# A change to a kernel

A Trainium2 kernel in raw Bass. Each change is traced through the code before it is run; then its result is given, and at the end why.

## The inputs

From the reference program:

~~~python
kernel_name = 'mk_recurrent_d2_jaxref_r8_2d42fd'
~~~

The reference program's inputs, by name, type and shape:

~~~text
L0_attn_in_features: float32 [8, 256, 128]
L0_attn_w_q: float32 [1024, 128]
L0_attn_w_k: float32 [1024, 128]
L0_attn_w_v: float32 [1024, 128]
L0_attn_w_o: float32 [128, 1024]
L0_ffn_wi: float32 [512, 128]
L0_ffn_bi: float32 [512]
L0_ffn_wo: float32 [128, 512]
L0_ffn_bo: float32 [128]
L0_ffn_lora_A: float32 [8, 16, 128]
L0_ffn_lora_B: float32 [8, 512, 16]
L0_ffn_gate_w: float32 [8, 128]
L0_ffn_gate_b: float32 [8]
L1_attn_Wq: float32 [256, 128]
L1_attn_Wk: float32 [256, 128]
L1_attn_Wv: float32 [256, 128]
L1_attn_Wo: float32 [128, 256]
L1_attn_lq1: float32 [16, 8]
L1_attn_lk1: float32 [16, 8]
L1_attn_lq2: float32 [16, 8]
L1_attn_lk2: float32 [16, 8]
L1_attn_rms_scale: float32 [16]
L1_ffn_Wr: float32 [128, 32]
L1_ffn_br: float32 [32]
L1_ffn_Wg_s: float32 [128, 64]
L1_ffn_bg_s: float32 [64]
L1_ffn_Wu_s: float32 [128, 64]
L1_ffn_bu_s: float32 [64]
L1_ffn_Wd_s: float32 [64, 128]
L1_ffn_bd_s: float32 [128]
L1_ffn_Wg: float32 [32, 128, 64]
L1_ffn_bg: float32 [32, 64]
L1_ffn_Wu: float32 [32, 128, 64]
L1_ffn_bu: float32 [32, 64]
L1_ffn_Wd: float32 [32, 64, 128]
L1_ffn_bd: float32 [32, 128]
~~~

## The kernel

This version passes the check below. Parts that the changes do not touch are left out, as marked.

~~~python
from contextlib import ExitStack
import numpy as np
import concourse.bass as bass
from concourse import mybir
ALU = mybir.AluOpType
ACT = mybir.ActivationFunctionType
F32 = mybir.dt.float32
BF16 = mybir.dt.bfloat16
U32 = mybir.dt.uint32
AX = mybir.AxisListType.X
P = 128
D = 128
BATCHES, SEQ = 8, 256
CHUNK = 512
CB = CHUNK // SEQ
TILES = CHUNK // P
CHUNKS = BATCHES * SEQ // CHUNK
EPS = 1e-5
MASKED = -1e30
OT = 1024 // P
E0, R0 = 8, 16
FB = 512 // P
SCALE0 = 1.0 / 32.0
HEADS, DH = 16, 8
HC = 2 * HEADS
DV = 2 * DH
HR = 3
VW1 = 32
SCALE1 = 1.0 / float(np.sqrt(DH))
NEG_ROW = 96
KROWS = NEG_ROW + 3
LAM0 = 0.8
GROUPS = 4
GH = HEADS // GROUPS
GHC = 2 * GH
E1, INNER = 32, 64
PAIRS = E1 // 2
TOPK = 8
MAX_UNITS = 3 * GROUPS
RING = {"turn0": 1, "keys0": 1, "inner0": 1, "scores0": 1, "picks0": 1, "probs0": 1, "out0": 1, "turn1": 1,
        "router1": 1, "queries1": 1, "keys1": 1, "values1": 1, "max": 1, "score": 3,
        **{f"hidden{h}": 1 for h in range(FB // 2)}}
MOE_AHEAD = 5
def order(text):
    steps = [tuple(int(x) if x.isdigit() else x for x in token.split("/")) for token in text.split()]
    alone = ("begin", "keep", "end", "fin", "setup", "stored")
    return [("front", *s) if len(s) == 1 and s[0] not in alone else s for s in steps]
def units(steps):
    out = []
    for s in steps:
        name = s[1] if s[0] == "front" else s[0]
        for n in range(RING.get(name, 0)):
            out.append((*s, n) if name == "score" else s)
    return out
OPENING = order("""
# ... lines 56 to 59 left out
ROUND = order("""
# ... lines 61 to 69 left out
LAST = order("""
# ... lines 71 to 74 left out
    values/1/2 back/1/2 moe/16 values/1/3 back/1/3 norm/1 moe/17 turn/1 moe/18 end fin
""")
assert len(units(OPENING)) % 2 == 0 and len(units(ROUND)) % 2 == 0
N_WEIGHTS = 13 + 4 + 1 + 4 + P // DV
N_CONSTS = 9
WB_IN = 32 * PAIRS // 4
QK_IN = 16 * 2 * 3
N_SETUP_VEC = 7
OPEN_LINKS = 42
ROUND_LINKS = 78
def build(nc, t):
    with ExitStack() as ctx:
        def sb(name, shape, dt=F32):
            return ctx.enter_context(nc.sbuf_tensor(name, shape, dt))
        def sem(name):
            return ctx.enter_context(nc.semaphore(name))
        pairs = [ctx.enter_context(nc.psum_tensor(f"scores{n}", [P, 2, 512], F32)) for n in range(2)]
        single = [ctx.enter_context(nc.psum_tensor(f"bank{n}", [P, 512], F32)) for n in range(4, 8)]
        bank = [pairs[0][:, 0, :], pairs[0][:, 1, :], pairs[1][:, 0, :], pairs[1][:, 1, :]] + [s[:, :] for s in single]
        ident = sb("ident", [P, P])
        identb = sb("identb", [P, P], BF16)
        mask_q = sb("mask_q", [P, 4, P], BF16)
        twos_row = sb("twos_row", [1, P])
        minus_half = sb("minus_half", [P, HC])
        zero = sb("zero", [P, TILES])
        waited = sb("waited", [P, 8])
# ... lines 101 to 166 left out
        xn1 = tmp0
        xnt1n = sb("xnt1n", [P, CHUNK])
        xnt1 = sb("xnt1", [P, CHUNK])
        rlog = sb("rlog", [P, TILES, E1])
        rexp = sb("rexp", [P, TILES, E1])
# ... lines 172 to 174 left out
        wsum = sb("wsum", [P, TILES])
        wtok = sb("wtok", [P, TILES, E1])
        wt = sb("wt", [E1, CHUNK])
        wb = sb("wb", [P, 2, 2, CHUNK])
        qkf = sb("qkf", [P, 4, CHUNK])
        parts = sb("parts", [P, 3, 4, CHUNK], BF16)
        qa = sb("qa", [KROWS, HC, SEQ], BF16)
        ka = sb("ka", [KROWS, HC, SEQ], BF16)
        v1 = sb("v1", [P, TILES, HEADS, VW1])
        nmax1 = sb("nmax1", [P, TILES, HC])
        mres = sb("mres", [P, TILES, HC])
        mparts = sb("mparts", [P, TILES, 3, HC], BF16)
        mrows = sb("mrows", [3 * HC, CHUNK], BF16)
        pkb = sb("pkb", [P, GHC * (SEQ + P)])
        pk = [parts[:, :, :, :].rearrange("p a f t -> p (a f t)").bitcast(F32), pkb[:, :]]
        pk0 = [r[:, 0:GHC * SEQ].rearrange("p (h q) -> p h q", q=SEQ) for r in pk]
        pk1 = [r[:, GHC * SEQ:GHC * (SEQ + P)].rearrange("p (h q) -> p h q", q=P) for r in pk]
        ot = sb("ot", [P, 2, SEQ])
        rl1 = sb("rl1", [P, 2, 2, GH])
        o12 = sb("o12", [P, 2, 2, GH, DV])
        oc = sb("oc", [P, TILES, HEADS * DV])
        osq = sb("osq", [P, 2, HEADS * DV])
        oms = sb("oms", [P, 2, HEADS])
        orms = sb("orms", [P, 2, HEADS])
        on = sb("on", [P, 2, HEADS * DV])
        oct_ = sb("oct", [P, 2, CHUNK])
        gt = sb("gt", [P, 2, CHUNK])
# ... lines 202 to 215 left out
        s_rooms = sem("rooms")
# ... lines 217 to 224 left out
        s_var0 = sem("var0")
        s_rstd0 = sem("rstd0")
# ... lines 227 to 281 left out
        s_mp_done = sem("mp_done")
        s_mrow_ps = sem("mrow_ps")
        s_mrow_sb = sem("mrow_sb")
        s_mrow_in = sem("mrow_in")
# ... lines 286 to 317 left out
        PER = dict(x_in=16, var0=1, rstd0=1, xn0=TILES, xnt_ps=1, xnt_sb=1, yk_ps=1, yk_sb=1, vw_ps=1, vw_sb=1,
                   s0_ps=CB, nb0=1, p0_done=TILES, pt_ps=CB, pt_sb=CB, att_ps=1, logits_ps=1, u_ps=1, lsub=1,
                   lexp_done=1, um_done=2, umt_ps=2, umt_sb=2, inter_ps=FB, inter2_ps=FB, ha_done=FB, hb_done=FB,
                   hsum_done=FB, z_ps=1, th0_done=TILES, var1=1, rstd1=1, xn1_done=TILES, xnt1_ps=1,
                   xnt1_sb=1, router_ps=1, rl_done=1, rexp_done=1, w_done=1, wt_ps=1, wt_sb=1, wt_stored=16,
                   qk_ps=4, qkf_done=4, part1=4, part2=4, part3=4, parts_stored=16 * 12,
                   v_ps=2, v_sb=2, max_ps=CB * MAX_UNITS, nmax_done=CB * MAX_UNITS,
                   mp_done=CB, mrow_ps=CB, mrow_sb=CB, mrow_in=16 * 3 * CB,
                   gate_ps=PAIRS + 1, gate_act=2 * (PAIRS + 1), ga_done=PAIRS,
                   up_ps=PAIRS + 1, h_done=PAIRS + 1, acc_ps=PAIRS + 1, sc_ps=CB * GROUPS * 3, pk_done=CB * GROUPS * 3, pk_masked=CB * GROUPS * 3,
                   pv_ps=CB * GROUPS, ot_sb=CB * GROUPS, ot_ps=CB * GROUPS, oc_done=CB * GROUPS, o_read=CB * GROUPS, ms_done=CB,
                   orms_done=CB, on_done=CB, oct_ps=CB, oct_sb=CB, s1_ps=1, fth_done=2, fg_done=1,
                   fin_ps=1, out_done=1, out_stored=16, keep_done=1, cur_done=1, z_read=1)
        def at(i, name, k):
            return i * PER[name] + k
        def ring_free(pe, i, c, before):
            kind = before[1] if before[0] == "front" else before[0]
            if kind == "max":
                _, b, g, u = before
                pe.wait_ge(s_nmax_done, at(i if b else c, "nmax_done", b * MAX_UNITS + 3 * g + u + 1))
            elif kind == "score":
                _, b, g, u = before
                pe.wait_ge(s_pk_done, at(i, "pk_done", 3 * (b * GROUPS + g) + u + 1))
            elif kind == "turn0":
                pe.wait_ge(s_xnt_sb, at(c, "xnt_sb", 1))
            elif kind == "keys0":
# ... lines 344 to 352 left out
            elif kind == "probs0":
                pe.wait_ge(s_pt_sb, at(c, "pt_sb", CB))
            elif kind.startswith("hidden"):
                pe.wait_ge(s_hb_done, at(c, "hb_done", 2 * int(kind[6:]) + 2))
            elif kind == "out0":
                pe.wait_ge(s_z_read, at(c, "z_read", 1))
            elif kind == "turn1":
                pe.wait_ge(s_xnt1_sb, at(c, "xnt1_sb", 1))
            elif kind == "router1":
                pe.wait_ge(s_rl_done, at(c, "rl_done", 1))
            elif kind == "queries1":
                pe.wait_ge(s_part1, at(c, "part1", 2))
            elif kind == "keys1":
                pe.wait_ge(s_part1, at(c, "part1", 4))
            elif kind == "values1":
                pe.wait_ge(s_v_sb, at(c, "v_sb", 2))
        def load_wb(queue, k):
            src = t["wt_dram"].rearrange("(j e) t -> e j t", e=2)
            for e in range(2):
                queue.dma_start(wb[e * INNER:(e + 1) * INNER, k % 2, :, :],
                             src[e, 2 * k:2 * k + 2, :].partition_broadcast(INNER)).then_inc(s_wb_in[k % 2], 16)
        block = ctx.enter_context(nc.Block())
        n_weights = [0]
        @block.sync
        def _(sp):
            def load_qk(b, g0, groups, signal):
                for n, dst in enumerate((qa, ka)):
                    row = 0
                    for width in (3, 2, 1):
                        first = 0 if n == 0 else 3 - width
                        src = t["parts_dram"][n, g0 * GHC:(g0 + groups) * GHC, first * DH:(first + width) * DH, b * SEQ:(b + 1) * SEQ]
                        sp.dma_start(dst[row:row + width * DH, g0 * GHC:(g0 + groups) * GHC, :],
                                     src.rearrange("h r t -> r h t")).then_inc(signal, 16)
                        row += width * DH
            def steps(names, c, i):
                for step in names:
                    if step == ("front", "load"):
                        sp.dma_start(x[:, :, :], t["x"][bass.ds(c, 1)].rearrange("c p t d -> (c p) t d")).then_inc(s_x_in, 16)
                    elif step == ("front", "values1"):
                        sp.wait_ge(s_part1, at(c, "part1", 4))
                        sp.wait_ge(s_part2, at(c, "part2", 4))
                        sp.wait_ge(s_part3, at(c, "part3", 4))
                        for n in range(2):
                            for a in range(3):
                                for f in range(2):
                                    r = a if n == 0 else 2 - a
                                    dst = t["parts_dram"][n, f * 2 * GHC:(f + 1) * 2 * GHC, r * DH:(r + 1) * DH, :]
                                    sp.dma_start(dst, parts[:, a, 2 * n + f, :]).then_inc(s_parts_stored, 16)
                        if i is not None:
                            sp.wait_ge(s_sc_ps, at(i, "sc_ps", 3 * CB * GROUPS))
                        sp.wait_ge(s_parts_stored, at(c, "parts_stored", 16 * 12))
                        if i is None:
                            sp.wait_ge(s_rooms, 5)
                        load_qk(0, 0, GROUPS, s_qk_first)
                    elif c is not None and step[0] == "end":
                        sp.wait_ge(s_wt_sb, at(c, "wt_sb", 1))
                        sp.wait_ge(s_wb_in0, i * WB_IN + WB_IN)
                        sp.wait_ge(s_wb_in1, i * WB_IN + WB_IN)
                        sp.dma_start(t["wt_dram"], wt[:, :]).then_inc(s_wt_stored, 16)
                    elif step[0] == "begin" and i is not None:
                        sp.wait_ge(s_wt_stored, at(c, "wt_stored", 16))
                        load_wb(sp, 0)
                        load_wb(sp, 1)
                    elif step[0] == "moe" and step[1] % 2 == 0 and 4 <= step[1] + 2 < PAIRS:
                        sp.wait_ge(s_ga_done, at(c if step[1] < MOE_AHEAD else i, "ga_done", step[1]))
                        load_wb(sp, step[1] // 2 + 1)
                    elif step[0] == "score" and step[1] == 0:
                        g = step[2]
                        sp.wait_ge(s_sc_ps, at(i, "sc_ps", 3 * (g + 1)))
                        load_qk(1, g, 1, s_qk_in[g])
                    elif step[0] == "fin":
                        sp.wait_ge(s_out_done, i + 2)
                        sp.dma_start(t["out"][bass.ds(i, 1)].rearrange("c p t d -> (c p) t d"), out[:, :, :]).then_inc(s_out_stored, 16)
            def load(dst, src):
                sp.dma_start(dst, src).then_inc(s_weights_in, 16)
                n_weights[0] += 1
            steps(OPENING[:1], 0, None)
# ... lines 430 to 434 left out
            for dst, name in ((wi_t, "wi_t"), (bi, "bi"), (lb, "lb"), (bo, "bo"), (wo_t, "wo_t")):
                sp.dma_start(dst[tuple(slice(None) for _ in dst.shape)], t[name]).then_inc(s_ffn_in, 16)
            for dst, name in ((wr, "wr"), (wq1, "wq1"), (wk1, "wk1"), (wv1, "wv1"),
                              (wo1, "wo1"), (wg, "wg"), (wu, "wu"), (wd, "wd"), (bd, "bd"),
# ... lines 439 to 457 left out
        def _(pe):
            mm = nc.tensor.matmul
            def fold(b, room, done):
                for o in range(OT):
                    last = mm(bank[b][:, 0:P], room[:, 0, o * P:(o + 1) * P], room[:, 1, o * P:(o + 1) * P],
                              start=(o == 0), stop=(o == OT - 1))
                last.then_inc(done, 1)
            pe.wait_ge(s_consts_ready, N_CONSTS)
            def front(name, c, i, pair):
# ... lines 467 to 495 left out
                elif name == "scores0":
                    pe.wait_ge(s_yk_sb, at(c, "yk_sb", 1))
                    for b in range(CB):
# ... lines 499 to 503 left out
                        mm(s[:, P:3 * P], xnt[:, base + P:base + SEQ], yk[:, base:base + SEQ], start=False, stop=True,
                           skip_group_check=True).then_inc(s_s0_ps, 1)
                elif name == "picks0":
                    for j in range(2):
# ... lines 508 to 511 left out
                elif name == "probs0":
                    for b in range(CB):
# ... lines 514 to 516 left out
                        nc.tensor.transpose(s[:, P:2 * P], p0[:, 2 * b + 1, 0:P], ident[:, :])
                        nc.tensor.transpose(s[:, 2 * P:3 * P], p0[:, 2 * b + 1, P:SEQ], ident[:, :]).then_inc(s_pt_ps, 1)
                elif name.startswith("hidden"):
                    blocks = [2 * int(name[6:]) + n for n in range(2)]
                    if i is None and blocks[0] == 0:
                        pe.wait_ge(s_ffn_in, 16 * 5)
                    for n, f in enumerate(blocks):
# ... lines 524 to 526 left out
                        mm(pairs[pair][:, n, :], lb[:, f * P:(f + 1) * P], umt[:, 0, :], start=False, stop=True,
                           skip_group_check=True).then_inc(s_inter_ps, 1)
                    for n, f in enumerate(blocks):
                        if f == 0:
                            pe.wait_ge(s_umt_sb, at(c, "umt_sb", 2))
                        pe.wait_ge(s_ha_done, at(c, "ha_done", f + 1))
                        mm(pairs[pair][:, n, :], lb[:, f * P:(f + 1) * P], umt[:, 1, :], start=False, stop=True,
                           skip_group_check=True).then_inc(s_inter2_ps, 1)
                elif name == "out0":
                    pe.wait_ge(s_vw_sb, at(c, "vw_sb", 1))
# ... lines 537 to 574 left out
                elif name == "weights1":
                    pe.wait_ge(s_w_done, at(c, "w_done", 1))
                    if i is not None:
                        pe.wait_ge(s_oct_sb, at(i, "oct_sb", CB))
                    for k in range(TILES):
                        last = nc.tensor.transpose(bank[4][0:E1, k * P:(k + 1) * P], wtok[:, k, :], ident[:, :])
                    last.then_inc(s_wt_ps, 1)
            def up(i, j):
                if j:
                    pe.wait_ge(s_h_done, at(i, "h_done", j))
                if j == PAIRS:
                    m = mm(bank[6][0:INNER, :], wus[:, :], xnt1[:, :], start=True, stop=True)
                else:
                    m = mm(bank[6], wu[:, j * P:(j + 1) * P], xnt1[:, :], start=True, stop=True)
                m.then_inc(s_up_ps, 1)
            def gate(i, j):
                if j:
                    pe.wait_ge(s_gate_act, at(i, "gate_act", 2 * j))
                else:
                    pe.wait_ge(s_out_done, i + 1)
                    pe.wait_ge(s_cur_done, at(i, "cur_done", 1))
                if j == PAIRS:
                    m = mm(bank[5][0:INNER, :], wgs[:, :], xnt1[:, :], start=True, stop=True)
                else:
                    m = mm(bank[5], wg[:, j * P:(j + 1) * P], xnt1[:, :], start=True, stop=True)
                m.then_inc(s_gate_ps, 1)
            def down(i, j):
                pe.wait_ge(s_h_done, at(i, "h_done", j + 1))
                if j == 0:
                    mm(bank[7], bd[:, :], wt[:, :], start=True, stop=False)
                if j == PAIRS:
                    m = mm(bank[7], wds[:, :], h1[0:INNER, j % HR, :], start=False, stop=True)
                else:
                    m = mm(bank[7], wd[:, j, :], h1[:, j % HR, :], start=False, stop=False)
                m.then_inc(s_acc_ps, 1)
            def scores(pair, row, cols, stat, move, rows, hc0, tile0, width):
                per = 512 // cols
                masked = stat is qa
                for n in range(2):
                    s = pairs[pair][:, n, :].rearrange("p (h c) -> p h c", c=cols)
                    if masked:
                        mm(s[:, :, cols - P:cols], identb[:, :], mask_q[:, 0:per, :], start=True, stop=False, skip_group_check=True)
                    for h in range(per):
                        hc = hc0 + n * per + h
                        last = mm(s[:, h, :], stat[0:rows, hc, row:row + P], move[0:rows, hc, tile0:tile0 + width],
                                  start=(h == 0 and not masked), stop=True, skip_group_check=True)
                return last
            def steps(names, c, i, ring):
                taken = 0
                order = ring + units(names)
                first_c = c if i is None else i
                def take():
                    nonlocal taken
                    if order[taken] is not None:
                        ring_free(pe, i, first_c if taken < 2 else c, order[taken])
                    taken += 1
                    return (taken - 1) % 2
                for step in names:
                    if step[0] == "front":
# ... lines 634 to 647 left out
                    elif step[0] == "max":
                        _, b, g, u = step
                        if u == 0:
                            if b == 0:
                                pe.wait_ge(s_qk_first, c * QK_IN + QK_IN)
                            else:
                                pe.wait_ge(s_qk_in[g], i * QK_IN + QK_IN)
                        pair = take()
                        if u == 0:
                            last = scores(pair, 0, P, qa, ka, NEG_ROW, GHC * g, 0, P)
                        else:
                            last = scores(pair, P, SEQ, qa, ka, NEG_ROW, GHC * g + 4 * (u - 1), 0, SEQ)
                        last.then_inc(s_max_ps, 1)
                    elif step[0] == "minus":
                        b = step[1]
                        pe.wait_ge(s_mp_done, at(i, "mp_done", b + 1))
                        if b:
                            pe.wait_ge(s_oct_sb, at(i, "oct_sb", b))
# ... lines 666 to 668 left out
                        for q in range(2):
                            last = mm(bank[4][0:3 * HC, q * P:(q + 1) * P],
                                      mparts[:, 2 * b + q, :, :].rearrange("p a h -> p (a h)"), identb[:, :],
                                      start=(q == 0), stop=True, skip_group_check=True)
                        last.then_inc(s_mrow_ps, 1)
                    elif step[0] == "score":
                        _, b, g = step
                        if g == 0:
                            pe.wait_ge(s_mrow_in, at(i, "mrow_in", 16 * 3 * (b + 1)))
                        for u in range(3):
                            pair = take()
                            if u < 2:
                                last = scores(pair, 0, SEQ, ka, qa, KROWS, g * GHC + 4 * u, 0, SEQ)
                            else:
                                last = scores(pair, P, P, ka, qa, KROWS, g * GHC, P, P)
                            last.then_inc(s_sc_ps, 1)
                    elif step[0] == "values":
                        _, b, g = step
                        n = b * GROUPS + g
                        if g == 0:
                            pe.wait_ge(s_mrow_sb, at(i, "mrow_sb", b + 1))
                        else:
                            pe.wait_ge(s_o_read, at(i, "o_read", n))
                        pe.wait_ge(s_pk_masked, at(i, "pk_masked", 3 * n + 2))
                        o = bank[4].rearrange("p (c q) -> p c q", c=2)
                        for hh in range(GH):
                            head = g * GH + hh
                            mm(o[32 * hh:32 * hh + 32, :, :], v1[:, 2 * b, head, :], pk0[g % 2][:, 2 * hh:2 * hh + 2, :],
                               start=True, stop=False, skip_group_check=True)
                        pe.wait_ge(s_pk_masked, at(i, "pk_masked", 3 * n + 3))
                        for hh in range(GH):
                            head = g * GH + hh
                            last = mm(o[32 * hh:32 * hh + 32, :, P:SEQ], v1[:, 2 * b + 1, head, :], pk1[g % 2][:, 2 * hh:2 * hh + 2, :],
                                      start=False, stop=True, skip_group_check=True)
# ... lines 703 to 719 left out
                    elif step[0] == "end":
                        pe.wait_ge(s_oct_sb, at(i, "oct_sb", CB))
                        if c is not None:
                            pe.wait_ge(s_wt_sb, at(c, "wt_sb", 1))
# ... lines 724 to 737 left out
        def _(act):
            A = nc.scalar.activation
            def front(name, c, i, pair):
# ... lines 741 to 790 left out
                elif name in ("queries1", "keys1"):
                    if i is not None and name == "queries1":
                        act.wait_ge(s_pv_ps, at(i, "pv_ps", CB * GROUPS))
                    for f in range(2):
                        n = f if name == "queries1" else 2 + f
# ... lines 796 to 806 left out
            def steps(names, c, i):
                taken = 0
                for step in names:
# ... lines 810 to 824 left out
                    elif step[0] == "moe":
                        j = step[1]
                        m = c if j < MOE_AHEAD else i
                        if j <= PAIRS:
                            rows = INNER if j == PAIRS else P
                            act.wait_ge(s_gate_ps, at(m, "gate_ps", j + 1))
                            if j >= 2:
                                act.wait_ge(s_h_done, at(m, "h_done", j - 1))
                            A(gt[0:rows, j % 2, :], bank[5][0:rows, :], ACT.Tanh, bias=bgh[0:rows, j:j + 1], scale=0.5).then_inc(s_gate_act, 1)
                            half, b = (0.5, bgh) if j == PAIRS else (1.0, bg)
                            A(gb[0:rows, j % 2, :], bank[5][0:rows, :], ACT.Identity, bias=b[0:rows, j:j + 1], scale=half).then_inc(s_gate_act, 1)
                    elif step[0] == "minus":
                        b = step[1]
                        act.wait_ge(s_mrow_ps, at(i, "mrow_ps", b + 1))
                        A(mrows[:, b * SEQ:(b + 1) * SEQ], bank[4][0:3 * HC, 0:SEQ], ACT.Copy).then_inc(s_mrow_sb, 1)
                        act.wait_ge(s_mrow_sb, at(i, "mrow_sb", b + 1))
                        for a in range(3):
                            act.dma_start(qa[NEG_ROW + a:NEG_ROW + a + 1, :, :],
                                          mrows[a * HC:(a + 1) * HC, b * SEQ:(b + 1) * SEQ]).then_inc(s_mrow_in, 16)
                    elif step[0] == "score":
                        _, b, g = step
                        n = b * GROUPS + g
                        if n >= 2:
                            act.wait_ge(s_pv_ps, at(i, "pv_ps", n - 1))
                        for u in range(3):
                            act.wait_ge(s_sc_ps, at(i, "sc_ps", 3 * n + u + 1))
                            src = pairs[(taken + u) % 2][:, :, :]
                            if u < 2:
                                dst = pk0[g % 2][:, 4 * u:4 * u + 4, :]
                                src = src.rearrange("p n (h c) -> p (n h) c", c=SEQ)
                            else:
                                dst = pk1[g % 2]
                                src = src.rearrange("p n (h c) -> p (n h) c", c=P)
                            A(dst, src, ACT.Exp, scale=SCALE1).then_inc(s_pk_done, 1)
                    elif step[0] == "values":
                        n = step[1] * GROUPS + step[2]
                        act.wait_ge(s_pv_ps, at(i, "pv_ps", n + 1))
                        if n:
                            act.wait_ge(s_ot_ps, at(i, "ot_ps", n))
                        A(ot[:, :, :], bank[4].rearrange("p (c q) -> p c q", c=2), ACT.Copy).then_inc(s_ot_sb, 1)
                    elif step[0] == "turn":
                        b = step[1]
                        act.wait_ge(s_oct_ps, at(i, "oct_ps", b + 1))
                        A(oct_[:, :, b * SEQ:(b + 1) * SEQ], bank[4].rearrange("p (f q) -> p f q", f=2), ACT.Copy).then_inc(s_oct_sb, 1)
                    elif step[0] == "end":
                        act.wait_ge(s_acc_ps, at(i, "acc_ps", PAIRS + 1))
                        A(fth[:, :], bank[7], ACT.Tanh, bias=bdsh[:, :], scale=0.5).then_inc(s_fth_done, 1)
                        A(fvh[:, :], bank[7], ACT.Identity, bias=bdsh[:, :], scale=0.5).then_inc(s_fth_done, 1)
                    taken += RING.get(name, 0)
            steps(OPENING, 0, None)
            with act.Fori(0, CHUNKS - 1) as i:
# ... lines 876 to 878 left out
        def _(pool):
            def const(ins):
                ins.then_inc(s_consts_ready, 1)
            const(pool.iota(iota8[:, :], pattern=[[1, E0]], base=0, channel_multiplier=0, allow_small_or_imprecise_dtypes=True))
            const(pool.memset(minus_half[:, :], -0.5))
            const(pool.memset(ident[:, :], 0.0))
            const(pool.memset(identb[:, :], 0.0))
            const(pool.memset(mask_q[:, :, :], 0.0))
            const(pool.memset(zero[:, :], 0.0))
            pool.wait_ge(s_consts_ready, 6)
            for m in (ident, identb):
                const(pool.affine_select(out=m[:, :], in_=m[:, :], compare_op=ALU.not_equal, fill=1.0, base=0,
                                         pattern=[[-1, P]], channel_multiplier=1))
            const(pool.affine_select(out=mask_q[:, :, :], in_=mask_q[:, :, :], compare_op=ALU.is_ge, fill=MASKED, base=0,
                                     pattern=[[0, 4], [-1, P]], channel_multiplier=1))
            pool.wait_ge(s_consts_ready, N_CONSTS)
            pw = nc.gpsimd.tensor_tensor
            def steps(names, c, i):
                for step in names:
                    if step == ("front", "norm0"):
                        pool.wait_ge(s_var0, at(c, "var0", 1))
                        pw(rstd[:, :], vare[:, :], minus_half[:, 0:TILES], ALU.pow).then_inc(s_rstd0, 1)
                        if i is None:
                            pool.memset(qa[0:NEG_ROW, :, :], 0.0).then_inc(s_rooms, 1)
                            pool.memset(ka[0:NEG_ROW, :, :], 0.0).then_inc(s_rooms, 1)
                            pool.wait_ge(s_rooms, 2)
                            pool.memset(ka[NEG_ROW:KROWS, :, :], 1.0).then_inc(s_rooms, 1)
                            pool.wait_ge(s_rooms, 3)
                            pool.memset(v1[:, :, :, :], 0.0).then_inc(s_rooms, 1)
                            pool.wait_ge(s_rooms, 4)
                            pool.memset(v1[:, :, :, DV:DV + 1], 1.0).then_inc(s_rooms, 1)
                    elif step == ("front", "norm1"):
                        pool.wait_ge(s_var1, at(c, "var1", 1))
                        pw(rstd[:, :], vare[:, :], minus_half[:, 0:TILES], ALU.pow).then_inc(s_rstd1, 1)
                    elif step[0] == "front" and step[1].startswith("hidden"):
                        for n in range(2):
                            f = 2 * int(step[1][6:]) + n
                            pool.wait_ge(s_ha_done, at(c, "ha_done", f + 1))
                            pool.wait_ge(s_hb_done, at(c, "hb_done", f + 1))
                            pw(ha[:, f, :], ha[:, f, :], hb[:, f % 2, :], ALU.add).then_inc(s_hsum_done, 1)
                    elif step[0] == "front" and step[1] in ("queries1", "keys1"):
                        for n in ((0, 1) if step[1] == "queries1" else (2, 3)):
                            pool.wait_ge(s_part2, at(c, "part2", n + 1))
                            pw(parts[:, 2, n, :], qkf[:, n, :], parts[:, 1, n, :], ALU.subtract).then_inc(s_part3, 1)
                    elif step[0] == "keep":
                        pool.wait_ge(s_xn1_done, at(i, "xn1_done", TILES))
                        pw(out[:, :, :], x1[:, :, :], zero[:, 0:1].unsqueeze(2).to_broadcast([P, TILES, D]), ALU.add).then_inc(s_keep_done, 1)
                    elif step[0] == "score":
                        _, b, g = step
                        for u, (dst, n) in enumerate(((pk0[g % 2][:, 0:4, 0:P], 4), (pk0[g % 2][:, 4:8, 0:P], 4), (pk1[g % 2], 8))):
                            pool.wait_ge(s_pk_done, at(i, "pk_done", 3 * (b * GROUPS + g) + u + 1))
                            w = 2 + 3 * (g % 2) + u
                            pw(waited[:, w:w + 1], minus_half[:, 0:1], minus_half[:, 0:1], ALU.add)
                            pool.affine_select(out=dst, in_=dst, compare_op=ALU.is_ge, fill=0.0, base=0,
                                               pattern=[[0, n], [1, P]], channel_multiplier=-1).then_inc(s_pk_masked, 1)
                    elif step[0] == "moe" and step[1] <= PAIRS:
                        j = step[1]
                        m = c if j < MOE_AHEAD else i
                        if j < PAIRS:
                            k = j // 2
                            pool.wait_ge(s_gate_act, at(m, "gate_act", 2 * j + 2))
                            pool.wait_ge(s_wb_in[k % 2], m * WB_IN + 32 * (k // 2 + 1))
                            pw(gb[:, j % 2, :], gb[:, j % 2, :], wb[:, k % 2, j % 2, :], ALU.mult).then_inc(s_ga_done, 1)
                    elif step[0] == "norm":
                        b = step[1]
                        pool.wait_ge(s_ms_done, at(i, "ms_done", b + 1))
                        pw(orms[:, :, :], oms[:, :, :], minus_half[:, :].rearrange("p (a b) -> p a b", a=2), ALU.pow).then_inc(s_orms_done, 1)
                    elif step[0] == "stored":
                        pool.wait_ge(s_out_stored, at(i, "out_stored", 16))
# ... lines 948 to 952 left out
        def _(dve):
            V = nc.vector
            count = [0]
            base_i = [None]
            def link(ins, by_copy=False):
                count[0] += 1
                ins.then_inc(s_dve_link, 1)
                if base_i[0] is None:
                    dve.wait_ge(s_dve_link, count[0])
                else:
                    dve.wait_ge(s_dve_link, base_i[0] + count[0])
                    if by_copy:
                        V.tensor_copy(waited[:, 0:1], iota8[:, 0:1])
            def setup(ins):
                ins.then_inc(s_setup_vec, 1)
# ... lines 968 to 970 left out
            def setup_late():
# ... lines 972 to 980 left out
                link(V.reduce_sum(lam_e[:, 0, :], lam_in[:, 0, :].rearrange("p (h d) -> p h d", d=DH), AX))
                V.reduce_sum(lam_e[:, 1, :], lam_in[:, 2, :].rearrange("p (h d) -> p h d", d=DH), AX).then_inc(s_lam_exp, 1)
                dve.wait_ge(s_setup_act, 1)
                link(V.scalar_tensor_tensor(out=lam[:, :], in0=lam_e[:, 0, :], scalar=LAM0, in1=lam_e[:, 1, :],
                                            op0=ALU.add, op1=ALU.subtract))
            def statistics(src, var_ready):
                for c in range(TILES):
                    ins = V.bn_stats(stats[:, c, :], src[:, c, :])
                link(ins, True)
                for c in range(TILES):
                    ins = V.bn_aggr(mv[:, c, :], stats[:, c, :])
                link(ins)
                V.tensor_scalar(vare[:, :], mv[:, :, 1], EPS, None, ALU.add).then_inc(var_ready, 1)
            def scale(src, dst, done):
                for c in range(TILES):
                    V.tensor_scalar(dst[:, c, :], src[:, c, :], mv[:, c, 0:1], rstd[:, c:c + 1], ALU.subtract, ALU.mult).then_inc(done, 1)
            def wide(ap, n):
                return ap.unsqueeze(2).to_broadcast([P, ap.shape[1], n])
            def front(name, c, i, pair):
# ... lines 1000 to 1100 left out
                        link(V.tensor_tensor(qkf[:, n, :], qkf[:, n, :], parts[:, 0, n, :], ALU.subtract))
                        V.tensor_copy(parts[:, 1, n, :], qkf[:, n, :]).then_inc(s_part2, 1)
                elif name == "values1":
                    if i is not None:
                        dve.wait_ge(s_pv_ps, at(i, "pv_ps", CB * GROUPS))
                    else:
                        dve.wait_ge(s_rooms, 5)
                    for n in range(2):
                        dve.wait_ge(s_v_ps, at(c, "v_ps", n + 1))
                        V.tensor_copy(v1[:, 2 * n:2 * n + 2, :, 0:DV].rearrange("p c h d -> p (c h) d"),
                                      pairs[pair][:, n, :].rearrange("p (g d) -> p g d", d=DV)).then_inc(s_v_sb, 1)
            def experts(i, j):
                rows = INNER if j == PAIRS else P
                dve.wait_ge(s_gate_act, at(i, "gate_act", 2 * j + 2))
                if j < PAIRS:
                    dve.wait_ge(s_ga_done, at(i, "ga_done", j + 1))
                if j >= HR:
                    dve.wait_ge(s_acc_ps, at(i, "acc_ps", j - HR + 1))
                link(V.scalar_tensor_tensor(out=h1[0:rows, j % HR, :], in0=gt[0:rows, j % 2, :], scalar=1.0,
                                            in1=gb[0:rows, j % 2, :], op0=ALU.add, op1=ALU.mult))
                dve.wait_ge(s_up_ps, at(i, "up_ps", j + 1))
                V.scalar_tensor_tensor(out=h1[0:rows, j % HR, :], in0=bank[6][0:rows, :], scalar=bu[0:rows, j:j + 1],
                                       in1=h1[0:rows, j % HR, :], op0=ALU.add, op1=ALU.mult).then_inc(s_h_done, 1)
            def steps(names, c, i, links):
                base_i[0] = links
                count[0] = 0
                taken = 0
                for step in names:
                    name = step[1] if step[0] == "front" else step[0]
                    pair = taken % 2
                    taken += RING.get(name, 0)
                    if step[0] == "front":
                        front(name, c, i, pair)
                    elif step[0] == "moe":
                        if 1 <= step[1] <= PAIRS + 1:
                            experts(c if step[1] < MOE_AHEAD else i, step[1] - 1)
                    elif step[0] == "setup":
                        setup_late()
                    elif step[0] == "max":
                        _, b, g, u = step
                        dve.wait_ge(s_max_ps, at(i if b else c, "max_ps", b * MAX_UNITS + 3 * g + u + 1))
                        if u == 0:
                            src = pairs[pair][:, :, :].rearrange("p n (h c) -> p (n h) c", c=P)
                            dst = nmax1[:, 2 * b, GHC * g:GHC * (g + 1)]
                        else:
                            src = pairs[pair][:, :, :].rearrange("p n (h c) -> p (n h) c", c=SEQ)
                            dst = nmax1[:, 2 * b + 1, GHC * g + 4 * (u - 1):GHC * g + 4 * u]
                        V.tensor_reduce(dst, src, AX, ALU.max, negate=True).then_inc(s_nmax_done, 1)
                    elif step[0] == "minus":
                        b = step[1]
                        dve.wait_ge(s_nmax_done, at(i, "nmax_done", (b + 1) * MAX_UNITS))
                        k = slice(2 * b, 2 * b + 2)
                        link(V.tensor_copy(mparts[:, k, 0, :], nmax1[:, k, :]))
                        link(V.tensor_tensor(mres[:, k, :], nmax1[:, k, :], mparts[:, k, 0, :], ALU.subtract))
                        link(V.tensor_copy(mparts[:, k, 1, :], mres[:, k, :]))
                        V.tensor_tensor(mparts[:, k, 2, :], mres[:, k, :], mparts[:, k, 1, :], ALU.subtract).then_inc(s_mp_done, 1)
# ... lines 1157 to 1199 left out
                n = steps(ROUND, i + 1, i, OPEN_LINKS + i * ROUND_LINKS)
            assert n == ROUND_LINKS, n
            steps(LAST, None, CHUNKS - 1, OPEN_LINKS + (CHUNKS - 1) * ROUND_LINKS)
def l0_and_l1_kernel(nc, a, out):
    t = dict(a)
    t["out"] = out
    t["parts_dram"] = nc.dram_tensor("parts_scratch", (2, HC, 3 * DH, CHUNK), BF16, kind="Internal").ap()
    t["wt_dram"] = nc.dram_tensor("wt_scratch", (E1, CHUNK), F32, kind="Internal").ap()
    build(nc, t)
def kernel(**inputs):
    import numpy as _np
    import concourse.bacc as _bacc
    from concourse import mybir as _mybir
    from concourse.bass_utils import run_bass_kernel_spmd as _run
    v = {k: _np.asarray(x) for k, x in inputs.items()}
    def rows(w, n):
        return w.reshape(n, -1, w.shape[1]).transpose(1, 0, 2)
    a = {
        "x": v["L0_attn_in_features"].reshape(CHUNKS, TILES, P, D).transpose(0, 2, 1, 3),
        "wkq": _np.stack([rows(v["L0_attn_w_k"], OT).reshape(P, -1), rows(v["L0_attn_w_q"], OT).reshape(P, -1)], 1),
        "wvo": _np.stack([rows(v["L0_attn_w_v"], OT).reshape(P, -1), rows(v["L0_attn_w_o"].T, OT).reshape(P, -1)], 1),
        "wi_t": v["L0_ffn_wi"].T,
        "bi": v["L0_ffn_bi"].reshape(FB, P).T,
        "wo_t": rows(v["L0_ffn_wo"].T, FB),
        "bo": v["L0_ffn_bo"].reshape(1, P),
        "la": v["L0_ffn_lora_A"].reshape(E0 * R0, D).T,
        "lb": v["L0_ffn_lora_B"].transpose(0, 2, 1).reshape(E0 * R0, 512),
        "gate_w": v["L0_ffn_gate_w"].T,
        "gate_b": v["L0_ffn_gate_b"],
        "wq1": v["L1_attn_Wq"].T, "wk1": v["L1_attn_Wk"].T, "wv1": v["L1_attn_Wv"].T,
        "wo1": rows(v["L1_attn_Wo"].T, 2),
        "lq1": v["L1_attn_lq1"].reshape(-1), "lk1": v["L1_attn_lk1"].reshape(-1),
        "lq2": v["L1_attn_lq2"].reshape(-1), "lk2": v["L1_attn_lk2"].reshape(-1),
        "rms": v["L1_attn_rms_scale"].reshape(DV, 1),
        "wr": v["L1_ffn_Wr"], "br": v["L1_ffn_br"],
        "wg": v["L1_ffn_Wg"].transpose(1, 0, 2).reshape(D, -1), "wu": v["L1_ffn_Wu"].transpose(1, 0, 2).reshape(D, -1),
        "wd": v["L1_ffn_Wd"].reshape(PAIRS, P, D).transpose(1, 0, 2),
        "bg": v["L1_ffn_bg"].reshape(PAIRS, P).T, "bu": v["L1_ffn_bu"].reshape(PAIRS, P).T,
        "bd": v["L1_ffn_bd"],
        "wgs": v["L1_ffn_Wg_s"], "wus": v["L1_ffn_Wu_s"], "wds": v["L1_ffn_Wd_s"],
        "bgs": v["L1_ffn_bg_s"].reshape(INNER, 1), "bus": v["L1_ffn_bu_s"].reshape(INNER, 1),
        "bds": v["L1_ffn_bd_s"].reshape(D, 1),
    }
    nc = _bacc.Bacc("TRN2", target_bir_lowering=False, num_devices=1)
    arrays, aps = {}, {}
    for name, x in a.items():
        x = _np.ascontiguousarray(x)
        arrays[f"in_{name}"] = x
        aps[name] = nc.dram_tensor(f"in_{name}", x.shape, _mybir.dt.from_np(x.dtype), kind="ExternalInput").ap()
    out = nc.dram_tensor("out", (CHUNKS, P, TILES, D), _mybir.dt.float32, kind="ExternalOutput").ap()
    l0_and_l1_kernel(nc, aps, out)
    r = _run(nc, [arrays], core_ids=[0])
    got = r.results[0]["out"]
    return got.transpose(0, 2, 1, 3).reshape(BATCHES, SEQ, D)
~~~

## The check

Each version is built for the chip and then run in the instruction-level simulator with its race detector on. The run must end, and the outputs must be finite and agree with the reference within bounds. A version can fail by a data race, a semaphore race, a deadlock, NaN or inf, wrong values, a read of memory that it has not written, or a refusal by the build. The simulator fills memory that was never written with NaN and refuses most reads of bytes that still belong to an earlier tile. The race detector takes semaphore waits and drains, with what follows from them, as order. Queue order serves between TensorE's matmuls and transposes, except in the row-tile case below; on another engine it does not order a compute instruction's write after an earlier compute instruction's read, whatever the distance. It also counts as data races, when nothing orders them, two engines on one PSUM bank and 32-partition quadrant, reads included; two matmuls from different row tiles of one tiling mode into one bank and quadrant; and two Pool instructions in which different Q7 cores both read or both write the same 16 partitions, the cores being counted from each operand's start partition. A wait on an engine's compute instruction covers its earlier compute instructions. Most reads of SBUF or PSUM bytes last written under another tensor's name are refused, padding included.

## Change 1, to the kernel above

~~~diff
--- before.py
+++ after.py
@@ -27,8 +27,9 @@
 HR = 3
 VW1 = 32
 SCALE1 = 1.0 / float(np.sqrt(DH))
-NEG_ROW = 96
-KROWS = NEG_ROW + 3
+TERMS = 6 * DH
+KROWS = TERMS + 3
+HALF = 64
 LAM0 = 0.8
 GROUPS = 4
 GH = HEADS // GROUPS
@@ -78,7 +79,7 @@
 N_WEIGHTS = 13 + 4 + 1 + 4 + P // DV
 N_CONSTS = 9
 WB_IN = 32 * PAIRS // 4
-QK_IN = 16 * 2 * 3
+QK_IN = 16 * 2 * 3 * 2
 N_SETUP_VEC = 7
 OPEN_LINKS = 42
 ROUND_LINKS = 78
@@ -178,8 +179,8 @@
         wb = sb("wb", [P, 2, 2, CHUNK])
         qkf = sb("qkf", [P, 4, CHUNK])
         parts = sb("parts", [P, 3, 4, CHUNK], BF16)
-        qa = sb("qa", [KROWS, HC, SEQ], BF16)
-        ka = sb("ka", [KROWS, HC, SEQ], BF16)
+        qa = sb("qa", [P, HEADS, SEQ], BF16)
+        ka = sb("ka", [P, HEADS, SEQ], BF16)
         v1 = sb("v1", [P, TILES, HEADS, VW1])
         nmax1 = sb("nmax1", [P, TILES, HC])
         mres = sb("mres", [P, TILES, HC])
@@ -322,7 +323,7 @@
                    xnt1_sb=1, router_ps=1, rl_done=1, rexp_done=1, w_done=1, wt_ps=1, wt_sb=1, wt_stored=16,
                    qk_ps=4, qkf_done=4, part1=4, part2=4, part3=4, parts_stored=16 * 12,
                    v_ps=2, v_sb=2, max_ps=CB * MAX_UNITS, nmax_done=CB * MAX_UNITS,
-                   mp_done=CB, mrow_ps=CB, mrow_sb=CB, mrow_in=16 * 3 * CB,
+                   mp_done=CB, mrow_ps=CB, mrow_sb=CB, mrow_in=16 * 6 * CB,
                    gate_ps=PAIRS + 1, gate_act=2 * (PAIRS + 1), ga_done=PAIRS,
                    up_ps=PAIRS + 1, h_done=PAIRS + 1, acc_ps=PAIRS + 1, sc_ps=CB * GROUPS * 3, pk_done=CB * GROUPS * 3, pk_masked=CB * GROUPS * 3,
                    pv_ps=CB * GROUPS, ot_sb=CB * GROUPS, ot_ps=CB * GROUPS, oc_done=CB * GROUPS, o_read=CB * GROUPS, ms_done=CB,
@@ -377,13 +378,14 @@
         def _(sp):
             def load_qk(b, g0, groups, signal):
                 for n, dst in enumerate((qa, ka)):
-                    row = 0
-                    for width in (3, 2, 1):
-                        first = 0 if n == 0 else 3 - width
-                        src = t["parts_dram"][n, g0 * GHC:(g0 + groups) * GHC, first * DH:(first + width) * DH, b * SEQ:(b + 1) * SEQ]
-                        sp.dma_start(dst[row:row + width * DH, g0 * GHC:(g0 + groups) * GHC, :],
-                                     src.rearrange("h r t -> r h t")).then_inc(signal, 16)
-                        row += width * DH
+                    for m in range(2):
+                        row = m * HALF
+                        for width in (3, 2, 1):
+                            first = 0 if n == 0 else 3 - width
+                            src = t["parts_dram"][n, g0 * GH:(g0 + groups) * GH, m, first * DH:(first + width) * DH, b * SEQ:(b + 1) * SEQ]
+                            sp.dma_start(dst[row:row + width * DH, g0 * GH:(g0 + groups) * GH, :],
+                                         src.rearrange("h r t -> r h t")).then_inc(signal, 16)
+                            row += width * DH
             def steps(names, c, i):
                 for step in names:
                     if step == ("front", "load"):
@@ -396,13 +398,13 @@
                             for a in range(3):
                                 for f in range(2):
                                     r = a if n == 0 else 2 - a
-                                    dst = t["parts_dram"][n, f * 2 * GHC:(f + 1) * 2 * GHC, r * DH:(r + 1) * DH, :]
+                                    dst = t["parts_dram"][n, f * 2 * GH:(f + 1) * 2 * GH, :, r * DH:(r + 1) * DH, :]
                                     sp.dma_start(dst, parts[:, a, 2 * n + f, :]).then_inc(s_parts_stored, 16)
                         if i is not None:
                             sp.wait_ge(s_sc_ps, at(i, "sc_ps", 3 * CB * GROUPS))
                         sp.wait_ge(s_parts_stored, at(c, "parts_stored", 16 * 12))
                         if i is None:
-                            sp.wait_ge(s_rooms, 5)
+                            sp.wait_ge(s_rooms, 3)
                         load_qk(0, 0, GROUPS, s_qk_first)
                     elif c is not None and step[0] == "end":
                         sp.wait_ge(s_wt_sb, at(c, "wt_sb", 1))
@@ -607,16 +609,17 @@
                 else:
                     m = mm(bank[7], wd[:, j, :], h1[:, j % HR, :], start=False, stop=False)
                 m.then_inc(s_acc_ps, 1)
-            def scores(pair, row, cols, stat, move, rows, hc0, tile0, width):
+            def scores(pair, row, cols, stat, move, rows, h0, tile0, width):
                 per = 512 // cols
                 masked = stat is qa
-                for n in range(2):
-                    s = pairs[pair][:, n, :].rearrange("p (h c) -> p h c", c=cols)
-                    if masked:
-                        mm(s[:, :, cols - P:cols], identb[:, :], mask_q[:, 0:per, :], start=True, stop=False, skip_group_check=True)
-                    for h in range(per):
-                        hc = hc0 + n * per + h
-                        last = mm(s[:, h, :], stat[0:rows, hc, row:row + P], move[0:rows, hc, tile0:tile0 + width],
+                s = [pairs[pair][:, m, :].rearrange("p (h c) -> p h c", c=cols) for m in range(2)]
+                if masked:
+                    for m in range(2):
+                        mm(s[m][:, :, cols - P:cols], identb[:, :], mask_q[:, 0:per, :], start=True, stop=False, skip_group_check=True)
+                for h in range(per):
+                    for m in range(2):
+                        half = slice(m * HALF, m * HALF + rows)
+                        last = mm(s[m][:, h, :], stat[half, h0 + h, row:row + P], move[half, h0 + h, tile0:tile0 + width],
                                   start=(h == 0 and not masked), stop=True, skip_group_check=True)
                 return last
             def steps(names, c, i, ring):
@@ -654,9 +657,9 @@
                                 pe.wait_ge(s_qk_in[g], i * QK_IN + QK_IN)
                         pair = take()
                         if u == 0:
-                            last = scores(pair, 0, P, qa, ka, NEG_ROW, GHC * g, 0, P)
+                            last = scores(pair, 0, P, qa, ka, TERMS, GH * g, 0, P)
                         else:
-                            last = scores(pair, P, SEQ, qa, ka, NEG_ROW, GHC * g + 4 * (u - 1), 0, SEQ)
+                            last = scores(pair, P, SEQ, qa, ka, TERMS, GH * g + 2 * (u - 1), 0, SEQ)
                         last.then_inc(s_max_ps, 1)
                     elif step[0] == "minus":
                         b = step[1]
@@ -674,13 +677,13 @@
                     elif step[0] == "score":
                         _, b, g = step
                         if g == 0:
-                            pe.wait_ge(s_mrow_in, at(i, "mrow_in", 16 * 3 * (b + 1)))
+                            pe.wait_ge(s_mrow_in, at(i, "mrow_in", 16 * 6 * (b + 1)))
                         for u in range(3):
                             pair = take()
                             if u < 2:
-                                last = scores(pair, 0, SEQ, ka, qa, KROWS, g * GHC + 4 * u, 0, SEQ)
+                                last = scores(pair, 0, SEQ, ka, qa, KROWS, g * GH + 2 * u, 0, SEQ)
                             else:
-                                last = scores(pair, P, P, ka, qa, KROWS, g * GHC, P, P)
+                                last = scores(pair, P, P, ka, qa, KROWS, g * GH, P, P)
                             last.then_inc(s_sc_ps, 1)
                     elif step[0] == "values":
                         _, b, g = step
@@ -838,9 +841,12 @@
                         act.wait_ge(s_mrow_ps, at(i, "mrow_ps", b + 1))
                         A(mrows[:, b * SEQ:(b + 1) * SEQ], bank[4][0:3 * HC, 0:SEQ], ACT.Copy).then_inc(s_mrow_sb, 1)
                         act.wait_ge(s_mrow_sb, at(i, "mrow_sb", b + 1))
-                        for a in range(3):
-                            act.dma_start(qa[NEG_ROW + a:NEG_ROW + a + 1, :, :],
-                                          mrows[a * HC:(a + 1) * HC, b * SEQ:(b + 1) * SEQ]).then_inc(s_mrow_in, 16)
+                        for m in range(2):
+                            for a in range(3):
+                                row = m * HALF + TERMS + a
+                                first = a * HC + m * HEADS
+                                act.dma_start(qa[row:row + 1, :, :],
+                                              mrows[first:first + HEADS, b * SEQ:(b + 1) * SEQ]).then_inc(s_mrow_in, 16)
                     elif step[0] == "score":
                         _, b, g = step
                         n = b * GROUPS + g
@@ -848,13 +854,9 @@
                             act.wait_ge(s_pv_ps, at(i, "pv_ps", n - 1))
                         for u in range(3):
                             act.wait_ge(s_sc_ps, at(i, "sc_ps", 3 * n + u + 1))
-                            src = pairs[(taken + u) % 2][:, :, :]
-                            if u < 2:
-                                dst = pk0[g % 2][:, 4 * u:4 * u + 4, :]
-                                src = src.rearrange("p n (h c) -> p (n h) c", c=SEQ)
-                            else:
-                                dst = pk1[g % 2]
-                                src = src.rearrange("p n (h c) -> p (n h) c", c=P)
+                            dst, cols = (pk0[g % 2][:, 4 * u:4 * u + 4, :], SEQ) if u < 2 else (pk1[g % 2], P)
+                            dst = dst.rearrange("p (h m) q -> p m h q", m=2)
+                            src = pairs[(taken + u) % 2][:, :, :].rearrange("p m (h q) -> p m h q", q=cols)
                             A(dst, src, ACT.Exp, scale=SCALE1).then_inc(s_pk_done, 1)
                     elif step[0] == "values":
                         n = step[1] * GROUPS + step[2]
@@ -899,13 +901,9 @@
                         pool.wait_ge(s_var0, at(c, "var0", 1))
                         pw(rstd[:, :], vare[:, :], minus_half[:, 0:TILES], ALU.pow).then_inc(s_rstd0, 1)
                         if i is None:
-                            pool.memset(qa[0:NEG_ROW, :, :], 0.0).then_inc(s_rooms, 1)
-                            pool.memset(ka[0:NEG_ROW, :, :], 0.0).then_inc(s_rooms, 1)
+                            pool.memset(ka[:, :, :], 1.0).then_inc(s_rooms, 1)
+                            pool.memset(v1[:, :, :, :], 0.0).then_inc(s_rooms, 1)
                             pool.wait_ge(s_rooms, 2)
-                            pool.memset(ka[NEG_ROW:KROWS, :, :], 1.0).then_inc(s_rooms, 1)
-                            pool.wait_ge(s_rooms, 3)
-                            pool.memset(v1[:, :, :, :], 0.0).then_inc(s_rooms, 1)
-                            pool.wait_ge(s_rooms, 4)
                             pool.memset(v1[:, :, :, DV:DV + 1], 1.0).then_inc(s_rooms, 1)
                     elif step == ("front", "norm1"):
                         pool.wait_ge(s_var1, at(c, "var1", 1))
@@ -1104,7 +1102,7 @@
                     if i is not None:
                         dve.wait_ge(s_pv_ps, at(i, "pv_ps", CB * GROUPS))
                     else:
-                        dve.wait_ge(s_rooms, 5)
+                        dve.wait_ge(s_rooms, 3)
                     for n in range(2):
                         dve.wait_ge(s_v_ps, at(c, "v_ps", n + 1))
                         V.tensor_copy(v1[:, 2 * n:2 * n + 2, :, 0:DV].rearrange("p c h d -> p (c h) d"),
@@ -1139,12 +1137,13 @@
                     elif step[0] == "max":
                         _, b, g, u = step
                         dve.wait_ge(s_max_ps, at(i if b else c, "max_ps", b * MAX_UNITS + 3 * g + u + 1))
+                        both = nmax1[:, 2 * b + min(u, 1), :].rearrange("p (m h) -> p m h", m=2)
                         if u == 0:
-                            src = pairs[pair][:, :, :].rearrange("p n (h c) -> p (n h) c", c=P)
-                            dst = nmax1[:, 2 * b, GHC * g:GHC * (g + 1)]
+                            src = pairs[pair][:, :, :].rearrange("p n (h c) -> p n h c", c=P)
+                            dst = both[:, :, GH * g:GH * (g + 1)]
                         else:
-                            src = pairs[pair][:, :, :].rearrange("p n (h c) -> p (n h) c", c=SEQ)
-                            dst = nmax1[:, 2 * b + 1, GHC * g + 4 * (u - 1):GHC * g + 4 * u]
+                            src = pairs[pair][:, :, :].rearrange("p n (h c) -> p n h c", c=SEQ)
+                            dst = both[:, :, GH * g + 2 * (u - 1):GH * g + 2 * u]
                         V.tensor_reduce(dst, src, AX, ALU.max, negate=True).then_inc(s_nmax_done, 1)
                     elif step[0] == "minus":
                         b = step[1]
@@ -1203,7 +1202,7 @@
 def l0_and_l1_kernel(nc, a, out):
     t = dict(a)
     t["out"] = out
-    t["parts_dram"] = nc.dram_tensor("parts_scratch", (2, HC, 3 * DH, CHUNK), BF16, kind="Internal").ap()
+    t["parts_dram"] = nc.dram_tensor("parts_scratch", (2, HEADS, 2, 3 * DH, CHUNK), BF16, kind="Internal").ap()
     t["wt_dram"] = nc.dram_tensor("wt_scratch", (E1, CHUNK), F32, kind="Internal").ap()
     build(nc, t)
 def kernel(**inputs):
~~~

### Trace

1. Hunks in order.
 - Constants: `TERMS = 48`, `KROWS = 51`, `HALF = 64` replace 96 and 99.
 - `QK_IN` goes from 96 to 192.
 - `qa`, `ka` become `[P, HEADS, SEQ]` bf16.
 - `mrow_in` becomes 192 per chunk.
 - `load_qk` gains a loop over `m`. `parts_dram` is 5-D. SP waits `s_rooms` 3.
 - `scores` writes half `m` of the partitions' products into bank `m` of a pair. Its callers pass head numbers and 48 or 51 rows.
 - ACT issues six row DMAs. The Exp operands are permuted.
 - Pool drops the `qa` memset and fills all of `ka` with 1.0. DVE waits `s_rooms` 3.
 - The max reduction writes `nmax1` in (m, h) order.
 - `parts_scratch` has shape (2, 16, 2, 24, 512).

2. Store layout. `parts[:, a, 2 * n + f, :]` is [128, 512]. The destination is heads 8f to 8f+7, both m, 8 rows, 512, so 8·2·8·512 = 128·512 elements. Feature p = 16h + 8m + d, the old hc = 2h + m, and (h, m) strides 24576 and 12288 merge into the old 16-entry dim. For n=0 r is 0, 1, 2; for n=1 it is 2, 1, 0. All 24 rows are written, with 2·3·2 = 12 DMAs, which matches 16·12.

3. Load layout. For m=0 the rows are 0–23, 24–39, 40–47; for m=1 they are 64–87, 88–103, 104–111. Row pairs give q0k2, q1k1, q2k0, q0k1, q1k0, q0k0, so the 48 products that the old first 48 rows held; old rows 48–95 were zeros. Source [heads, r, t] rearranged to r h t matches `dst`. DMAs per call: 2·2·3 = 12, times 16 is 192 = `QK_IN`. PE waits `c * QK_IN + QK_IN`: 192, 384, and 768 for chunk 3. The same count serves `s_qk_in[g]`, one call per chunk and group.

4. Are any operand rows read unwritten? The max pass reads rows 0–47 and 64–111 of both, all loaded. The score pass reads 0–50 and 64–114. In `ka`, rows 48–50 and 112–114 keep 1.0 from `pool.memset(ka[:, :, :], 1.0)`, since loads stop at rows 47 and 111. In `qa`, those rows come from the ACT DMAs: `row = m * HALF + TERMS + a` gives 48, 49, 50, 112, 113, 114. PE waits on `mrow_in` before `score`. Rows 51–63 and 115–127 of `qa` have no reader in the printed lines.

5. Rooms semaphore. Pool increments for the `ka` memset, the `v1` memset, then after waiting for 2 the `v1` ones column: total 3. SP and DVE wait for 3, which cannot be met without all three. The two memsets touch different tensors, and the ones column follows a wait on the zero fill, so the Q7 cores are ordered. No printed wait for 4 or 5 remains.

6. Negative max rows. With u=0, `both[:, :, GH * g:GH * (g + 1)]` is [P, 2, 4], columns 16m + 4g + h. With u=1 and 2, columns are 16m + 4g + 2(u−1) + h in tile 2b+1. The four groups cover all 32. `minus` carries these 32 columns through `mparts`, so `mrows` row is 32a + 16m + h. `first = a * HC + m * HEADS` gives 0, 32, 64 and 16, 48, 80, each 16 rows against `qa[row:row+1, :, :]`, 16·256. Consistent. The count is 6·16 = 96 per b: waits at 96 and 192, base 192 per chunk.

7. Could a row DMA of b=1 overwrite `qa` while b=0 scores still read it? ACT waits `mrow_ps` b+1, from a PE matmul gated by `mp_done`, which needs all maxima of b=1. Those need `s_qk_in[3]`, issued by SP after `sc_ps` reaches 12, the last b=0 score. Closed. Loads into rows 0–47 and 64–111 never meet the negative rows. `load_qk(1, g, 1, ...)` rewrites heads 4g to 4g+3 only after `sc_ps` 3(g+1), the group that reads just those heads. The next chunk's load waits all 24 scores.

8. Matmul placement, the most delicate point. K is 48 or 51 at partition 0 or 64, both operands alike, so row tiles of 64 rows at legal positions 0 and 64. Question: do two row tiles reach one bank? `s[m]` is `pairs[pair][:, m, :]`, so tile 0 writes only bank 0 of the pair and tile 64 only bank 1. The Trainium skill's PSUM page forbids different row tiles of one mode in one bank; here they stay apart. The mask product, K=128, writes each bank first; it is of another tiling mode, outside the clause on row tiles of one mode. `down` already puts K=32 `bd`, K=128 `wd` and K=64 `wds` into `bank[7]`, although all start at row 0. A detector that compared a full-array matmul with a tile starting at row 64 would object; the stated check is narrower. This remains the residual doubt.

9. Accumulation bits. Masked: each bank's mask has start=True, then products add on masked columns and overwrite the cleared rest. Unmasked: h=0 starts in each bank, and later h find clear bits and overwrite. Nothing opens two groups with start in one bank. For cols=128, per=4 heads per bank; for cols=256, per=2; both give eight or four maps as before.

10. Completion. Only the final m=1 product increments `s_max_ps` or `s_sc_ps`. The TensorE page says matmuls finish in program order even when tiles overlap, so the m=0 products are covered.

11. Exp. Source [P, 2, h, q], destination `p (h m) q -> p m h q`. For u=1, bank m slot h lands at 4 + 2h + m: head 4g + 2 + h, hc local 2(2+h) + m, equal. For u=2, four heads by two maps fill all eight. `values` still reads `2 * hh:2 * hh + 2`. The slots ACT writes per u are unchanged as a set, so Pool's masking of 0:4, 4:8 and 8 after `pk_done` stays aligned. Three free dims fit the operand layout, as in the reduction, where the reduced axis is still innermost.

12. Names and space. `half`, `m`, `row`, `first` are local; `moe` sets `m` anew. `qa` and `ka` shrink from 16 to 8 KiB per partition each. The omitted parts of `steps`, `front` and `ring_free` are not judged; the printed `max` and `score` ring waits count units, whose number is unchanged.

13. Weighing. Counts, layout permutation, initial values and hazards all agree. The riskiest new access is the row tile at partition 64 writing bank 1, closed by `s = [pairs[pair][:, m, :]...` which gives each tile its own bank. The expectation is a pass, with the mask-to-tile ordering as the remaining risk.

Verdict before the run: it passes the check (chance of passing: 84 in 100).

### Result

The version passed the check. It also gave the right result on a Trainium2 chip.

## Why change 1 passed

A near version failed with a data race:

~~~text
RaceCondition: Serialization hazard (Pool instruction with Q7 core 2 writing SBUF partitions 32-47 then Pool instruction with Q7 core 0 writing SBUF partitions 32-47): the earlier instruction is Pool instruction #15 and engine Pool is only synchronized with Pool instructions through #14 when the current instruction issues; two Q7 cores both reading, or both writing, the same 16 SBUF partitions at the same time can corrupt data and hang the Pool engine (seen on trn2 hardware). Make the Pool engine wait for the earlier instruction's completion before it issues the current one.
Earlier instruction:
[cut]
~~~

From that version to this one:

~~~diff
--- before.py
+++ after.py
@@ -405,5 +405,5 @@
                         sp.wait_ge(s_parts_stored, at(c, "parts_stored", 16 * 12))
                         if i is None:
-                            sp.wait_ge(s_rooms, 4)
+                            sp.wait_ge(s_rooms, 3)
                         load_qk(0, 0, GROUPS, s_qk_first)
                     elif c is not None and step[0] == "end":
@@ -902,8 +902,7 @@
                         pw(rstd[:, :], vare[:, :], minus_half[:, 0:TILES], ALU.pow).then_inc(s_rstd0, 1)
                         if i is None:
-                            for m in range(2):
-                                pool.memset(ka[m * HALF + 32:(m + 1) * HALF, :, :], 1.0).then_inc(s_rooms, 1)
+                            pool.memset(ka[:, :, :], 1.0).then_inc(s_rooms, 1)
                             pool.memset(v1[:, :, :, :], 0.0).then_inc(s_rooms, 1)
-                            pool.wait_ge(s_rooms, 3)
+                            pool.wait_ge(s_rooms, 2)
                             pool.memset(v1[:, :, :, DV:DV + 1], 1.0).then_inc(s_rooms, 1)
                     elif step == ("front", "norm1"):
@@ -1104,5 +1103,5 @@
                         dve.wait_ge(s_pv_ps, at(i, "pv_ps", CB * GROUPS))
                     else:
-                        dve.wait_ge(s_rooms, 4)
+                        dve.wait_ge(s_rooms, 3)
                     for n in range(2):
                         dve.wait_ge(s_v_ps, at(c, "v_ps", n + 1))
~~~

The place that could most easily have broken is the Pool fill of `ka`. The rule comes from the check and the message: two Pool instructions in which different Q7 cores both write the same 16 partitions need a wait between them, whichever tensor each names, with cores counted from the operand's start partition.

Here `pool.memset(ka[:, :, :], 1.0)` starts at partition 0, as do the `rstd` power before it and `pool.memset(v1[:, :, :, :], 0.0)` after it. Core k therefore writes 16k to 16k+15 in all three, and no wait is needed among them. `pool.wait_ge(s_rooms, 2)` orders the fills before the overlapping ones column.

The near version wrote `ka[m * HALF + 32:(m + 1) * HALF, :, :]`. Its m=0 memset started at partition 32, so core 0 wrote 32-47, where a partition-0 instruction has core 2. The message does not name the pair; the earlier instruction is likely the `rstd` power, with no Pool wait between.

The kernel before the change also had a start at 96, `pool.memset(ka[NEG_ROW:KROWS, :, :], 1.0)`. `pool.wait_ge(s_rooms, 2)` before it and `pool.wait_ge(s_rooms, 3)` after it protected it.

Row tiles 0 and 64 also stay apart, because `s[m]` gives each its own bank.

The trace in hindsight. Step 8 showed that the two row tiles keep to separate banks but left the mask product in doubt, and step 5 touched the Pool risk, but for a wrong reason. Step 5's conclusion "so the Q7 cores are ordered" is false for the `ka` and `v1` memsets. No wait stands between them, so different cores are not ordered across the two, and that they "touch different tensors", though true, does not matter to this rule. They are safe because both start at partition 0 and each core keeps its own 16 partitions; the `rstd` power just before was not checked.

The recounts hold: 192 for `QK_IN`, 96 per b for `mrow_in`, rooms total 3, `sc_ps` 12 and 24. The result settles step 8's doubt about a K=128 mask product and a tile at row 64 in one bank, for the simulator's check and for the reported chip run.

To carry over. When a Pool memset's partition range is changed, compare its start partition with the neighbouring Pool instructions, whatever tensors they name: a different start can put different Q7 cores on the same 16 partitions, and where both write them or both read them it then needs a wait or an explicit drain.
